# Expert stage re-pipelined across tiles: staggered PE, ACT and DVE steps, with two offset expert tables for grouped register loads

A Trainium2 kernel in raw Bass, reviewed for correctness before it was run.

## The reference

~~~python
import numpy as np
import jax
import jax.numpy as jnp
def _softmax(x, axis=-1):
    return jax.nn.softmax(x, axis=axis)
def _gelu(x):
    return jax.nn.gelu(x, approximate=True)
def _silu(x):
    return jax.nn.silu(x)
def _sigmoid(x):
    return jax.nn.sigmoid(x)
def _layernorm(x, axis=-1, eps=1e-05):
    m = jnp.mean(x, axis=axis, keepdims=True)
    v = jnp.var(x, axis=axis, keepdims=True)
    return (x - m) / jnp.sqrt(v + eps)
def _scatter_add(tgt, idx, src, axis=0):
    return tgt.at[idx].add(src)
def _segment_sum(src, seg, n):
    return jax.ops.segment_sum(src, seg, n)
kernel_name = 'mk_macaron_d1_jaxref_r8_c7bf56'
def setup_inputs(seed: int=0):
    np.random.seed(seed)
    _w = jnp.asarray
    def _L0_attn_setup():
        import jax, jax.numpy as jnp
        import numpy as np
        D_MODEL = 128
        D_STATE = 64
        HEADDIM = 64
        EXPAND = 2
        D_INNER = D_MODEL * EXPAND
        NHEADS = D_INNER // HEADDIM
        D_IN_PROJ = 2 * D_INNER + 2 * D_STATE + NHEADS
        BATCH, SEQLEN = (4, 512)
        def layernorm(x, w, b, eps=1e-05):
            mu = jnp.mean(x, axis=-1, keepdims=True)
            var = jnp.mean(jnp.square(x - mu), axis=-1, keepdims=True)
            return (x - mu) * jax.lax.rsqrt(var + eps) * w + b
        def _selective_scan(x_multi, A, Bm, Cm, dt):
            Bb, L, H, P = x_multi.shape
            N = Bm.shape[-1]
            dA = jnp.minimum(jnp.exp(dt * A[None, None, :]), 0.99)
            def step(h, inp):
                x_t, B_t, C_t, dA_t = inp
                dBx = jnp.einsum('bhp,bn->bhpn', x_t, B_t)
                h = jnp.clip(dA_t[:, :, None, None] * h + dBx, -10.0, 10.0)
                y_t = jnp.einsum('bn,bhpn->bhp', C_t, h)
                return (h, y_t)
            h0 = jnp.zeros((Bb, H, P, N), dtype=x_multi.dtype)
            xs = (jnp.moveaxis(x_multi, 1, 0), jnp.moveaxis(Bm, 1, 0), jnp.moveaxis(Cm, 1, 0), jnp.moveaxis(dA, 1, 0))
            _, y = jax.lax.scan(step, h0, xs)
            return jnp.moveaxis(y, 0, 1)
        key = jax.random.key(seed)
        ks = jax.random.split(key, 5)
        x = jax.random.normal(ks[0], (BATCH, SEQLEN, D_MODEL), dtype=jnp.float32)
        in_proj_w = jax.random.normal(ks[1], (D_IN_PROJ, D_MODEL), dtype=jnp.float32) * 0.5 * np.sqrt(2.0 / (D_IN_PROJ + D_MODEL))
        out_proj_w = jax.random.normal(ks[2], (D_MODEL, D_INNER), dtype=jnp.float32) * 0.5 * np.sqrt(2.0 / (D_MODEL + D_INNER))
        A_log = jnp.log(jnp.arange(1, NHEADS + 1, dtype=jnp.float32))
        dt_bias = jax.random.normal(ks[3], (NHEADS,), dtype=jnp.float32) * 0.01 + 0.1
        Dparam = jnp.ones((NHEADS,), dtype=jnp.float32)
        return {'x': x, 'in_proj_w': in_proj_w, 'out_proj_w': out_proj_w, 'A_log': A_log, 'dt_bias': dt_bias, 'Dparam': Dparam, 'ln_w': jnp.ones((D_INNER,), jnp.float32), 'ln_b': jnp.zeros((D_INNER,), jnp.float32), 'ni_w': jnp.ones((D_MODEL,), jnp.float32), 'ni_b': jnp.zeros((D_MODEL,), jnp.float32), 'no_w': jnp.ones((D_MODEL,), jnp.float32), 'no_b': jnp.zeros((D_MODEL,), jnp.float32)}
    _L0_attn_in = _L0_attn_setup()
    def _L0_ffn_setup():
        import jax, jax.numpy as jnp
        import numpy as np
        E, K, H, F, R = (8, 2, 128, 256, 64)
        B, S = (2, 256)
        key = jax.random.key(seed)
        k0, k1, k2, k3, k4 = jax.random.split(key, 5)
        return {'hidden_states': jax.random.normal(k0, (B, S, H), dtype=jnp.float32), 'W_A': jax.random.normal(k1, (E, R, H), dtype=jnp.float32) * 0.02, 'W_B': jax.random.normal(k2, (E, F, R), dtype=jnp.float32) * 0.02, 'W_up': jax.random.normal(k3, (E, F, H), dtype=jnp.float32) * 0.02, 'W_down': jax.random.normal(k4, (E, H, F), dtype=jnp.float32) * 0.02}
    _L0_ffn_in = _L0_ffn_setup()
    _d = {'L0_attn_x': _L0_attn_in['x'], 'L0_attn_in_proj_w': _L0_attn_in['in_proj_w'], 'L0_attn_out_proj_w': _L0_attn_in['out_proj_w'], 'L0_attn_A_log': _L0_attn_in['A_log'], 'L0_attn_dt_bias': _L0_attn_in['dt_bias'], 'L0_attn_Dparam': _L0_attn_in['Dparam'], 'L0_attn_ln_w': _L0_attn_in['ln_w'], 'L0_attn_ln_b': _L0_attn_in['ln_b'], 'L0_attn_ni_w': _L0_attn_in['ni_w'], 'L0_attn_ni_b': _L0_attn_in['ni_b'], 'L0_attn_no_w': _L0_attn_in['no_w'], 'L0_attn_no_b': _L0_attn_in['no_b'], 'L0_ffn_W_A': _L0_ffn_in['W_A'], 'L0_ffn_W_B': _L0_ffn_in['W_B'], 'L0_ffn_W_up': _L0_ffn_in['W_up'], 'L0_ffn_W_down': _L0_ffn_in['W_down']}
    _x0 = _d['L0_attn_x']
    _d['L0_attn_x'] = jax.random.normal(jax.random.fold_in(jax.random.key(seed), 1), (16, 512, 128), dtype=_x0.dtype)
    del _x0
    return _d
def reference(L0_attn_x, L0_attn_in_proj_w, L0_attn_out_proj_w, L0_attn_A_log, L0_attn_dt_bias, L0_attn_Dparam, L0_attn_ln_w, L0_attn_ln_b, L0_attn_ni_w, L0_attn_ni_b, L0_attn_no_w, L0_attn_no_b, L0_ffn_W_A, L0_ffn_W_B, L0_ffn_W_up, L0_ffn_W_down):
    def _L0_attn_ref(x, in_proj_w, out_proj_w, A_log, dt_bias, Dparam, ln_w, ln_b, ni_w, ni_b, no_w, no_b):
        import jax, jax.numpy as jnp
        import numpy as np
        D_MODEL = 128
        D_STATE = 64
        HEADDIM = 64
        EXPAND = 2
        D_INNER = D_MODEL * EXPAND
        NHEADS = D_INNER // HEADDIM
        D_IN_PROJ = 2 * D_INNER + 2 * D_STATE + NHEADS
        BATCH, SEQLEN = (4, 512)
        def layernorm(x, w, b, eps=1e-05):
            mu = jnp.mean(x, axis=-1, keepdims=True)
            var = jnp.mean(jnp.square(x - mu), axis=-1, keepdims=True)
            return (x - mu) * jax.lax.rsqrt(var + eps) * w + b
        def _selective_scan(x_multi, A, Bm, Cm, dt):
            Bb, L, H, P = x_multi.shape
            N = Bm.shape[-1]
            dA = jnp.minimum(jnp.exp(dt * A[None, None, :]), 0.99)
            def step(h, inp):
                x_t, B_t, C_t, dA_t = inp
                dBx = jnp.einsum('bhp,bn->bhpn', x_t, B_t)
                h = jnp.clip(dA_t[:, :, None, None] * h + dBx, -10.0, 10.0)
                y_t = jnp.einsum('bn,bhpn->bhp', C_t, h)
                return (h, y_t)
            h0 = jnp.zeros((Bb, H, P, N), dtype=x_multi.dtype)
            xs = (jnp.moveaxis(x_multi, 1, 0), jnp.moveaxis(Bm, 1, 0), jnp.moveaxis(Cm, 1, 0), jnp.moveaxis(dA, 1, 0))
            _, y = jax.lax.scan(step, h0, xs)
            return jnp.moveaxis(y, 0, 1)
        Bb, L, Dm = x.shape
        x_norm = layernorm(x, ni_w, ni_b)
        zxbcdt = jnp.einsum('bld,ed->ble', x_norm, in_proj_w)
        z = zxbcdt[..., :D_INNER]
        x_ssm = zxbcdt[..., D_INNER:2 * D_INNER]
        Bm = zxbcdt[..., 2 * D_INNER:2 * D_INNER + D_STATE]
        Cm = zxbcdt[..., 2 * D_INNER + D_STATE:2 * D_INNER + 2 * D_STATE]
        dt = zxbcdt[..., 2 * D_INNER + 2 * D_STATE:]
        dt = jnp.clip(jax.nn.softplus(dt + dt_bias[None, None, :]), 0.001, 0.1)
        A = -jnp.exp(A_log)
        x_multi = x_ssm.reshape(Bb, L, NHEADS, HEADDIM)
        y = _selective_scan(x_multi, A, Bm, Cm, dt)
        y = y + x_multi * Dparam[None, None, :, None]
        y = y.reshape(Bb, L, D_INNER)
        y = y * jax.nn.silu(z)
        y = layernorm(y, ln_w, ln_b)
        y = jnp.einsum('ble,de->bld', y, out_proj_w)
        y = jnp.clip(y, -10.0, 10.0)
        y = layernorm(y, no_w, no_b)
        return y
    def _L0_ffn_ref(hidden_states, W_A, W_B, W_up, W_down):
        import jax, jax.numpy as jnp
        import numpy as np
        E, K, H, F, R = (8, 2, 128, 256, 64)
        B, S = (2, 256)
        orig_shape = hidden_states.shape
        x = hidden_states.reshape(-1, orig_shape[-1])
        num_experts = W_A.shape[0]
        gate_hidden = jnp.einsum('nh,erh->ner', x, W_A)
        scores = jnp.sqrt(jnp.sum(gate_hidden * gate_hidden, axis=-1))
        topk_scores, topk_idx = jax.lax.top_k(scores, K)
        topk_w = jax.nn.softmax(topk_scores, axis=-1)
        w_full = jnp.sum(jax.nn.one_hot(topk_idx, num_experts, dtype=topk_w.dtype) * topk_w[..., None], axis=1)
        g = jnp.einsum('ner,efr->nef', gate_hidden, W_B)
        up = jnp.einsum('nh,efh->nef', x, W_up)
        y = jnp.einsum('nef,ehf->neh', jax.nn.silu(g) * up, W_down)
        out = jnp.einsum('neh,ne->nh', y, w_full)
        return out.reshape(orig_shape)
    x = L0_attn_x
    x = x + 0.5 * _L0_ffn_ref(_layernorm(x, axis=-1), L0_ffn_W_A, L0_ffn_W_B, L0_ffn_W_up, L0_ffn_W_down)
    x = x + _L0_attn_ref(_layernorm(x, axis=-1), L0_attn_in_proj_w, L0_attn_out_proj_w, L0_attn_A_log, L0_attn_dt_bias, L0_attn_Dparam, L0_attn_ln_w, L0_attn_ln_b, L0_attn_ni_w, L0_attn_ni_b, L0_attn_no_w, L0_attn_no_b)
    x = x + 0.5 * _L0_ffn_ref(_layernorm(x, axis=-1), L0_ffn_W_A, L0_ffn_W_B, L0_ffn_W_up, L0_ffn_W_down)
    return x
_drawn_inputs = setup_inputs
def setup_inputs(seed=0):
    import zlib
    import numpy as np
    out = dict(_drawn_inputs(seed))
    spreads = {'L0_attn_Dparam': (1.0, 0.2),
     'L0_attn_ln_w': (1.0, 0.2),
     'L0_attn_ln_b': (0.0, 0.1),
     'L0_attn_ni_w': (1.0, 0.2),
     'L0_attn_ni_b': (0.0, 0.1),
     'L0_attn_no_w': (1.0, 0.2),
     'L0_attn_no_b': (0.0, 0.1)}
    factors = {'L0_ffn_W_A': 8.0, 'L0_ffn_W_B': 8.0, 'L0_ffn_W_up': 8.0, 'L0_ffn_W_down': 8.0}
    for name, (base, spread) in spreads.items():
        noise = np.random.default_rng([zlib.crc32(name.encode()), seed]).standard_normal(out[name].shape)
        drawn = base * np.exp(spread * noise) if base else spread * noise
        out[name] = jnp.asarray(drawn.astype(out[name].dtype))
    for name, factor in factors.items():
        out[name] = (out[name] * factor).astype(out[name].dtype)
    return out
~~~

## The kernel before

This version passed the check below.

Parts that the change does not touch are left out, as marked.

~~~python
import numpy as np
import concourse.bass as bass
from concourse import mybir
from contextlib import ExitStack
F32 = mybir.dt.float32
BF16 = mybir.dt.bfloat16
I32 = mybir.dt.int32
U32 = mybir.dt.uint32
ALU = mybir.AluOpType
ACT = mybir.ActivationFunctionType
AX = mybir.AxisListType
P = 128
BATCH, SEQ, D = 16, 512, 128
TOK = BATCH * SEQ
TILES = TOK // P
GT = SEQ // P
GROUPS = TILES // GT
E, K2, R, F = 8, 2, 64, 256
INNER, STATE, HEADS, HD = 256, 64, 4, 64
REG = TOK + P
ETILES = TOK * K2 // P + E
SPARE = E * P
EPS = 1e-5
MAGIC = float(0x5F3759DF)
NZX = 2 * INNER
NBD = STATE + HEADS
CUM = GT * NBD
CARRY = 256
BLOCK = 16
STATE_MAX = 9.8
DECAY_MIN = -0.5
LOADS = 14
LOG_CAP = float(np.log(0.99))
C_ID, C_TRI, C_STRICT, C_LAST = 0, P, 2 * P, 3 * P
C_IOTA = 4 * P
C_REG = C_IOTA + E
C_PART = C_REG + E
C_ROW = C_PART + 1
C_N = C_ROW + ETILES
class Chain:
    def __init__(self, eng, sem):
        self.eng, self.sem, self.n = eng, sem, 0
    def __call__(self, ins):
        self.n += 1
        return ins.then_inc(self.sem, 1)
    def sync(self):
        self.eng.wait_ge(self.sem, self.n)
    def restart(self):
        self.sync()
        self.eng.sem_clear(self.sem)
        self.n = 0
def macaron(nc, x, consts, wA_T, wA, wB_T, wUp_T, wDn_T, in_T, out_T, vecs, dt_bias, A_log, Dparam,
            no_w, no_b, out, debug=None):
    ctx = ExitStack()
    with ctx:
        def sb(name, shape, dt=F32):
            return ctx.enter_context(nc.sbuf_tensor(name, shape, dt))
        def ps(name, shape=(P, 512), dt=F32):
            return ctx.enter_context(nc.psum_tensor(name, list(shape), dt))
        def sem(name):
            return ctx.enter_context(nc.semaphore(name))
        xg = [nc.dram_tensor(f"rows_by_expert{n}", (E * REG + SPARE, D), F32).ap() for n in range(2)]
        yg = [nc.dram_tensor(f"expert_results{n}", (ETILES * P, D), F32).ap() for n in range(2)]
        X = sb("X", [P, TILES, D])
        X2 = sb("X2", [P, TILES, D])
        cst = sb("cst", [P, C_N])
        WAT = sb("WAT", [P, E * R])
        work = sb("work", [P, 5, GT, INNER])
        wide = work[:, :, :, :].rearrange("p k t n -> p (k t n)")
        WBT, WA = wide[0:R, 0:E * F], wide[0:R, E * F:E * (F + D)]
        WUG = sb("WUG", [P, E, 2 * F])
        WDT = sb("WDT", [P, E, 2, D])
        WIN = sb("WIN", [P, NZX + NBD + STATE])
        WOUT = sb("WOUT", [P, 2, D])
        ident, tri = cst[:, C_ID:C_ID + P], cst[:, C_TRI:C_TRI + P]
        lastrow = cst[:, C_LAST:C_LAST + P]
        strict_bf = sb("strict_bf", [P, P], BF16)
# ... lines 78 to 86 left out
        now, nob = sb("now", [P, D]), sb("nob", [P, D])
        OH = sb("OH", [P, TILES * K2, E], BF16)
        SLOT = sb("SLOT", [P, TILES * K2])
        W12s = [sb(f"W12_{n}", [P, TILES, K2]) for n in range(2)]
        base = sb("base", [P, GT + 1, E])
        xn = sb("xn", [P, 4, GT, D])
        xT = sb("xT", [P, GT, P])
        sq = sb("sq", [P, GT, E * R])
        ss, sc = sb("ss", [P, GT, E]), sb("sc", [P, GT, E])
        nt1, nt2 = sb("nt1", [P, GT * E]), sb("nt2", [P, GT * E])
        mx, mi = sb("mx", [P, GT, 8]), sb("mi", [P, GT, 8], U32)
        mif = sb("mif", [P, GT, K2])
        pre = sb("pre", [P, GT, E])
        pick = sb("pick", [P, GT * K2, E])
        slot_u = [sb(f"slot_u{q}", [P, GT * K2], U32) for q in range(4)]
        slot_g = [sb(f"slot_g{n}", [P, GT * K2], U32) for n in range(2)]
        ediff, eexp, den = sb("ediff", [P, GT]), sb("eexp", [P, GT]), sb("den", [P, GT])
        st = sb("st", [P, GT, 6])
        mv = sb("mv", [P, GT, 2])
        lnv, lnr = sb("lnv", [P, GT]), sb("lnr", [P, GT])
        cnt, cnt_i, ntl, tend = sb("cnt", [P, E]), sb("cnt_i", [P, E], I32), sb("ntl", [P, E]), sb("tend", [P, E])
        toff, tadj = sb("toff", [P, E]), sb("tadj", [P, E])
        below = sb("below", [P, ETILES, E])
        row_f, exp_f = sb("row_f", [P, ETILES]), sb("exp_f", [P, ETILES])
        tab_row, tab_exp = sb("tab_row", [P, ETILES], I32), sb("tab_exp", [P, ETILES], I32)
        zidx = sb("zidx", [P, E], U32)
        xr = sb("xr", [P, 4, D])
        xrT = sb("xrT", [P, 2, P])
        sg = sb("sg", [P, 2, F])
        hh = sb("hh", [P, 2, F])
        hT = sb("hT", [P, 2, 2, P])
        yo = sb("yo", [P, 4, D])
        G = sb("G", [P, 2, GT * K2, D])
        SLOTU = sb("SLOTU", [P, TILES * K2], U32)
        fin = sb("fin", [P, 2, GT, D])
        x1g, xh = sb("x1g", [P, GT, D]), sb("xh", [P, GT, D])
        xhT = sb("xhT", [P, GT, P])
        BTs, CTs = sb("BTs", [STATE, GT, P]), sb("CTs", [STATE, GT, P])
        Bt, Binf = sb("Bt", [P, GT, STATE]), sb("Binf", [P, GT])
        dt_e, dt_z, dt_q, dt_p, decay = [sb(n, [P, GT, HEADS]) for n in ("dt_e", "dt_z", "dt_q", "dt_p", "decay")]
        e_cum, e_neg, e_end, h_cum = [sb(n, [P, GT, HEADS]) for n in ("e_cum", "e_neg", "e_end", "h_cum")]
        Gm = sb("Gm", [P, GT, P])
        th, zs, xd, xw, yb = [work[:, k] for k in range(5)]
        Wb = sb("Wb", [P, GT, INNER], BF16)
        S = sb("S", [STATE, 2, INNER])
        kmax, bnd = sb("kmax", [P, HEADS]), sb("bnd", [P, GT, HEADS])
        ok_state, ok_decay = sb("ok_state", [P, GT, HEADS]), sb("ok_decay", [P, GT, HEADS])
        yT = sb("yT", [P, 2, GT, P])
        ob = sb("ob", [P, GT, D])
        state_u = sb("state_u", [P, 2, 2, STATE])
        state, step_u = state_u[:, 0], state_u[:, 1]
        ok_all, flag = sb("ok_all", [P, 1]), sb("flag", [P, 1], I32)
        X_, X2_ = X[:, :, :].rearrange("p n d -> p (n d)"), X2[:, :, :].rearrange("p n d -> p (n d)")
        OH_ = OH[:, :, :].rearrange("p n e -> p (n e)")
        W12_ = [w[:, :, :].rearrange("p n c -> p (n c)") for w in W12s]
        WUG_ = WUG[:, :, :].rearrange("p e f -> p (e f)")
        WDT_ = WDT[:, :, :, :].rearrange("p e c d -> p (e c d)")
        B = [ps(f"bank{n}") for n in range(8)]
# ... lines 145 to 151 left out
        passed = sem("passed")
        def wait_on(eng, semaphore, value):
            eng.wait_ge(semaphore, value)
            eng.sem_inc(passed, 1)
        def rsqrt(ch, dst, src, tmp):
            ch(v.tensor_scalar(dst.bitcast(I32), src.bitcast(I32), -0.5, MAGIC, ALU.mult, ALU.add))
            for _ in range(3):
                ch.sync()
# ... lines 160 to 175 left out
        def norm_apply(t, dst, src):
            return v.tensor_scalar(dst, src, mv[:, t, 0:1], lnr[:, t:t + 1], ALU.subtract, ALU.mult)
        def tiles_of(arr, g):
            return [arr[:, bass.ds((g * GT + t) * D, D)] for t in range(GT)]
        def route_sems(n, slots):
            names = ("rows_ready", "rowsT_made", "rowsT_ready", "gate_made", "squared", "squares_used",
                     "chosen", "ranked", "diff_ready", "diff_exp", "placed")
            sems = {k: sem(f"gate{n}_{k}") for k in names}
            sems["n"] = min(n, 2) - 1
            sems["scattered"] = [sem(f"gate{n}_scattered{q}") for q in range(slots)]
            return sems
        def route_credits(r):
            v.sem_inc(r["squared"], 2)
# ... lines 189 to 195 left out
        def route_choose(ch, r, g, q, bank):
# ... lines 197 to 236 left out
            for c in range(K2):
                oh = OH_[:, bass.ds(g * (GT * K2 * E), GT * K2 * E)].rearrange("p (t c e) -> p t c e", c=K2, e=E)
                ch(v.tensor_tensor(pick[:, :, :].rearrange("p (t c) e -> p t c e", c=K2)[:, :, c, :], oh[:, :, c, :],
                                   pre[:, :, :], ALU.mult))
            ch.sync()
            slots = SLOT[:, bass.ds(g * (GT * K2), GT * K2)]
            ch(v.tensor_reduce(slots, pick[:, :, :], AX.X, ALU.add))
            ch.sync()
            v.tensor_copy(slot_u[q][:, :], slots).then_inc(r["placed"], 1)
        def route_pe_gate(r, g, q):
            pe.wait_ge(r["rowsT_ready"], g)
            for t in range(GT):
                pe.wait_ge(r["rows_ready"], g * GT + (t + 1))
                last = pe.transpose(B[0][:, t * P:(t + 1) * P], xn[:, q, t, :], ident)
            last.then_inc(r["rowsT_made"], 1)
            pe.wait_ge(r["rowsT_ready"], g + 1)
            for t in range(GT):
                pe.wait_ge(r["squared"], g * GT + (t + 1))
                pe.matmul(B[1 + t % 2][:, :], xT[:, t, :], WAT[:, :], start=True, stop=True)\
                    .then_inc(r["gate_made"], 1)
        def route_pe_rank(r, g, bank):
            pe.wait_ge(r["chosen"], g + 1)
            pe.wait_ge(r["placed"], g)
            oh = OH_[:, bass.ds(g * (GT * K2 * E), GT * K2 * E)].rearrange("p (t c e) -> p t c e", c=K2, e=E)
            for at, w in ((0, strict_bf), (GT * E, ones_bf)):
                for c in range(K2):
                    last = pe.matmul(bank[:, at:at + GT * E], w[:, :], oh[:, :, c, :], start=c == 0, stop=c == K2 - 1)
            last.then_inc(r["ranked"], 1)
        def route_act(r, g):
            act.wait_ge(r["rowsT_made"], g + 1)
            act.wait_ge(r["gate_made"], g * GT)
            act.activation(xT[:, :, :].rearrange("p t k -> p (t k)"), B[0][:, :], ACT.Copy).then_inc(r["rowsT_ready"], 1)
            for t in range(GT):
                act.wait_ge(r["gate_made"], g * GT + (t + 1))
# ... lines 271 to 275 left out
        def route_pool(r, n, g, q):
            wait_on(pool, r["placed"], g + 1)
            for t in range(GT):
                for c in range(K2):
                    i = t * K2 + c
                    pool.indirect_dma_start(xg[n], bass.IndirectOffsetOnAxis(ap=slot_u[q][:, i:i + 1], axis=0),
                                            xn[:, q, t, :], None).then_inc(r["scattered"][q], 16)
        def tables(ch, tab_ready, zidx_ready, slots_ready):
            reg = cst[:, C_REG:C_REG + E]
            ch(v.tensor_scalar(zidx[:, :], base[:, 0, :], cst[:, C_PART:C_PART + 1], None, ALU.add))
            ch(v.tensor_tensor(cnt[:, :], base[:, 0, :], reg, ALU.subtract))
            ch.sync()
            v.sem_inc(zidx_ready, 1)
            ch(v.tensor_scalar(cnt_i[:, :], cnt[:, :], float(P - 1), None, ALU.add))
            ch.sync()
            ch(v.tensor_scalar(cnt_i[:, :], cnt_i[:, :], 7, None, ALU.arith_shift_right))
            ch.sync()
            ch(v.tensor_copy(ntl[:, :], cnt_i[:, :]))
            ch.sync()
            ch(v.tensor_copy(tend[:, 0:1], ntl[:, 0:1]))
            ch.sync()
            for e in range(1, E):
                ch(v.tensor_tensor(tend[:, e:e + 1], tend[:, e - 1:e], ntl[:, e:e + 1], ALU.add))
                ch.sync()
            ch(v.tensor_tensor(toff[:, :], tend[:, :], ntl[:, :], ALU.subtract))
            ch(v.tensor_scalar(tadj[:, :], ntl[:, :], -float(P), float(REG), ALU.mult, ALU.add))
            ch.sync()
            ch(v.scalar_tensor_tensor(out=toff[:, :], in0=toff[:, :], scalar=float(P), in1=reg, op0=ALU.mult, op1=ALU.subtract))
            rows = cst[:, C_ROW:C_ROW + ETILES]
            ch(v.tensor_scalar(row_f[:, :], rows, 1.0 / P, None, ALU.mult))
            ch.sync()
            ch(v.tensor_tensor(below[:, :, :], row_f[:, :].unsqueeze(2).broadcast_to([P, ETILES, E]),
                               tend[:, :].unsqueeze(1).broadcast_to([P, ETILES, E]), ALU.is_ge))
            ch.sync()
            ch(v.tensor_reduce(exp_f[:, :], below[:, :, :], AX.X, ALU.add))
            ch.sync()
            ch(v.tensor_tensor(below[:, :, :], below[:, :, :], tadj[:, :].unsqueeze(1).broadcast_to([P, ETILES, E]), ALU.mult))
            ch.sync()
            ch(v.tensor_reduce(row_f[:, :], below[:, :, :], AX.X, ALU.add))
            ch(v.tensor_scalar(tab_exp[:, :], exp_f[:, :], float(E - 1), None, ALU.min))
            ch.sync()
            ch(v.tensor_tensor(tab_row[:, :], row_f[:, :], rows, ALU.add))
            ch.sync()
            v.sem_inc(tab_ready, 1)
            n = TILES * K2
            ch(v.tensor_tensor(below[:, 0:n, :], OH[:, :, :], toff[:, :].unsqueeze(1).broadcast_to([P, n, E]), ALU.mult))
            ch.sync()
            ch(v.tensor_reduce(row_f[:, 0:n], below[:, 0:n, :], AX.X, ALU.add))
            ch.sync()
            ch(v.tensor_tensor(SLOTU[:, :], SLOT[:, :], row_f[:, 0:n], ALU.add))
            ch.sync()
            v.sem_inc(slots_ready, 1)
        def sweep(n, zidx_ready, swept):
            pool.wait_ge(zidx_ready, 1)
            for e in range(E):
                pool.indirect_dma_start(xg[n], bass.IndirectOffsetOnAxis(ap=zidx[:, e:e + 1], axis=0),
                                        zeros[:, 0, :], None).then_inc(swept, 16)
        def expert_sems(n):
            names = ("rowsT_made", "rowsT_ready", "ug_made", "silu_ready", "h_ready", "hT_made", "hT_ready",
                     "y_made", "y_ready")
            sems = {k: sem(f"ex{n}_{k}") for k in names}
            sems["in"] = [sem(f"ex{n}_in{u}") for u in range(4)]
            sems["stored"] = [sem(f"ex{n}_stored{u}") for u in range(4)]
            return sems
        def slots4(u):
            return slice(u, u + 1)
        def expert_pe_T(s, j, u, turn, first):
            pe.wait_ge(s["in"][u], (turn + 1) * 16)
            if not first:
                pe.wait_ge(s["rowsT_ready"], j - 1)
            pe.transpose(B[u % 2][:, 0:P], xr[:, u, :], ident).then_inc(s["rowsT_made"], 1)
        def expert_pe_up(s, j, u, first, eid):
            pe.wait_ge(s["rowsT_ready"], j + 1)
            if not first:
                pe.wait_ge(s["h_ready"], j - 1)
            pe.matmul(B[2 + u % 2][:, :], xrT[:, u % 2, :], WUG_[:, bass.ds(eid * (2 * F), 2 * F)], start=True, stop=True)\
                .then_inc(s["ug_made"], 1)
        def expert_pe_down(s, j, u, first, eid):
            pe.wait_ge(s["h_ready"], j + 1)
            if not first:
                pe.wait_ge(s["hT_ready"], j - 1)
            for c in range(2):
                last = pe.transpose(B[4 + u % 2][:, c * P:(c + 1) * P], hh[:, u % 2, c * P:(c + 1) * P], ident)
            last.then_inc(s["hT_made"], 1)
            pe.wait_ge(s["hT_ready"], j + 1)
            if not first:
                pe.wait_ge(s["y_ready"], j - 1)
            for c in range(2):
                last = pe.matmul(B[6 + u % 2][:, 0:D], hT[:, u % 2, c, :], WDT_[:, bass.ds(eid * (2 * D) + c * D, D)],
                                 start=c == 0, stop=c == 1)
            last.then_inc(s["y_made"], 1)
        def turns_of_tiles(eng, step):
            turns = ETILES // 4
            for u in range(4):
                step(u, u, 0, u < 2, False)
            with eng.Fori(1, turns - 1) as turn:
                for u in range(4):
                    step(turn * 4 + u, u, turn, False, False)
            for u in range(4):
                step((turns - 1) * 4 + u, u, turns - 1, False, u == 3)
        def experts_pe(s, tab_ready):
            pe.wait_ge(tab_ready, 1)
            eid = {}
            def step(j, u, turn, first, last):
                if isinstance(j, int) and j == 0:
                    expert_pe_T(s, 0, 0, 0, True)
                if u == 0:
                    for w in range(4):
                        pe.reg_load(regs[4 + w] if False else regs[w], tab_exp[0:1, bass.ds(j + w, 1)])
                eid[u] = pe.snap(regs[u], min_val=0, max_val=E - 1)
                if not last:
                    nu = (u + 1) % 4
                    expert_pe_T(s, j + 1, nu, turn + (u == 3), isinstance(j, int) and j + 1 < 2)
                expert_pe_up(s, j, u, first, eid[u])
                if not (isinstance(j, int) and j == 0):
                    pass
                expert_pe_down(s, j, u, first, eid[u])
            regs = [pe.alloc_register(f"expert{n_unique[0]}_{w}") for w in range(4)]
            n_unique[0] += 1
            turns_of_tiles(pe, step)
        n_unique = [0]
        def experts_act(s):
            def step(j, u, turn, first, last):
                act.wait_ge(s["ug_made"], j + 1)
                if not first:
                    act.wait_ge(s["h_ready"], j - 1)
                act.activation(sg[:, u % 2, :], B[2 + u % 2][:, F:2 * F], ACT.Silu).then_inc(s["silu_ready"], 1)
                act.wait_ge(s["y_made"], j + 1)
                act.wait_ge(s["stored"][u], turn * 16)
                act.activation(yo[:, u, :], B[6 + u % 2][:, 0:D], ACT.Copy).then_inc(s["y_ready"], 1)
            turns_of_tiles(act, step)
        def experts_dve(s):
            def step(j, u, turn, first, last):
                v.wait_ge(s["rowsT_made"], j + 1)
                if not first:
                    v.wait_ge(s["ug_made"], j - 1)
                v.tensor_copy(xrT[:, u % 2, :], B[u % 2][:, 0:P]).then_inc(s["rowsT_ready"], 1)
                v.wait_ge(s["silu_ready"], j + 1)
                if not first:
                    v.wait_ge(s["hT_made"], j - 1)
                v.tensor_tensor(hh[:, u % 2, :], sg[:, u % 2, :], B[2 + u % 2][:, 0:F], ALU.mult).then_inc(s["h_ready"], 1)
                v.wait_ge(s["hT_made"], j + 1)
                if not first:
                    v.wait_ge(s["y_made"], j - 1)
                v.tensor_copy(hT[:, u % 2, :, :].rearrange("p c k -> p (c k)"), B[4 + u % 2][:, 0:2 * P])\
                    .then_inc(s["hT_ready"], 1)
            turns_of_tiles(v, step)
        def experts_sp(s, n, r, tab_ready, swept, slots):
            for q in range(slots):
                sp.wait_ge(r["scattered"][q], 16 * GT * K2 * (GROUPS // slots))
            sp.wait_ge(swept, 16 * E)
            sp.wait_ge(zeroed[n], 16)
            sp.wait_ge(tab_ready, 1)
            def step(j, u, turn, first, last):
                row = sp.value_load(tab_row[0:1, bass.ds(j, 1)], min_val=0, max_val=E * REG + SPARE - P)
                if not (isinstance(turn, int) and turn == 0):
                    sp.wait_ge(s["rowsT_made"], j - 3)
                sp.dma_start(xr[:, u, :], xg[n][bass.ds(row, P), :]).then_inc(s["in"][u], 16)
            turns_of_tiles(sp, step)
        def experts_pool(s, n):
            def step(j, u, turn, first, last):
                pool.wait_ge(s["y_ready"], j + 1)
                pool.dma_start(yg[n][bass.ds(j * P, P), :], yo[:, u, :]).then_inc(s["stored"][u], 16)
            turns_of_tiles(pool, step)
        def all_stored(eng, s):
            for u in range(4):
                eng.wait_ge(s["stored"][u], 16 * (ETILES // 4))
        def gather(n, g, q, own, gathered, own_sem=None):
            pool.tensor_copy(slot_g[q][:, :], SLOTU[:, bass.ds(g * (GT * K2), GT * K2)]).then_inc(own_sem or pool_own, 1)
            wait_on(pool, own_sem or pool_own, own)
            for i in range(GT * K2):
                pool.indirect_dma_start(G[:, q, i, :], None, yg[n],
                                        bass.IndirectOffsetOnAxis(ap=slot_g[q][:, i:i + 1], axis=0)).then_inc(gathered, 16)
        def combine(ch, n, g, q, srcs, dst):
            for c in range(K2):
                for t in range(GT):
                    w = W12_[n][:, bass.ds(g * (GT * K2) + (t * K2 + c), 1)]
                    ch(v.scalar_tensor_tensor(out=dst[t], in0=G[:, q, t * K2 + c, :], scalar=w,
                                              in1=srcs[t] if c == 0 else dst[t], op0=ALU.mult, op1=ALU.add))
                ch.sync()
        def per_head(a):
            return a.unsqueeze(2).broadcast_to([a.shape[0], HEADS, HD])
        def heads(a):
            return a.rearrange("p (h c) -> p h c", c=HD)
        m = {k: sem(f"mix_{k}") for k in (
            "combined", "xh_ready", "xhT_made", "xhT_ready", "bd_made", "bcT_made", "bcT_ready", "dt_in", "dt_exp",
            "decay_ready", "cum_made", "exps_ready", "zx_made", "tanh_ready", "xw_ready", "cb_made", "Gm_ready",
            "Binf_ready", "wb_ready", "state_made", "S_ready", "y_made", "y_used", "bound_ready", "carry_made",
            "yn_ready", "ynT_made", "yT_ready", "o_made", "o_used")}
        gathered_m = sem("gathered_m")
        def mix_dve(ch, g, c, before, general=False):
            v.wait_ge(gathered_m, (c + 1) * (16 * GT * K2))
            combine(ch, 0, g, 0, tiles_of(X_, g), [x1g[:, t, :] for t in range(GT)])
# ... lines 469 to 478 left out
            ch.sync()
            ch(v.tensor_scalar(dt_e[:, :, :], dt_e[:, :, :], 20.0, None, ALU.min))
            ch.sync()
            v.sem_inc(m["dt_in"], 1)
            ch(v.tensor_copy(Bt[:, :, :], bd[:, :, 0:STATE]))
            ch.sync()
            ch(v.tensor_reduce(Binf[:, :], Bt[:, :, :], AX.X, ALU.max, apply_absolute_value=True))
            ch.sync()
            v.sem_inc(m["Binf_ready"], 1)
            v.wait_ge(m["dt_exp"], c + 1)
            ch(v.tensor_scalar(dt_e[:, :, :], dt_p[:, :, :], 0.12, None, ALU.min))
            ch.sync()
            ch(v.tensor_scalar(dt_q[:, :, :], dt_e[:, :, :], 2.0, None, ALU.add))
            ch.sync()
            ch(v.reciprocal(dt_q[:, :, :], dt_q[:, :, :]))
# ... lines 494 to 505 left out
            ch.sync()
            ch(v.tensor_scalar(dt_p[:, :, :], dt_p[:, :, :], 0.001, 0.1, ALU.max, ALU.min))
            ch.sync()
            ch(v.tensor_tensor(dt_p[:, :, :], dt_p[:, :, :], nAb[:, :].unsqueeze(1).broadcast_to([P, GT, HEADS]), ALU.mult))
            ch.sync()
            if general:
                general_dve(ch, g, c)
            else:
                chunks_dve(ch, c)
            norm_stats(ch, [yb[:, t, :] for t in range(GT)])
# ... lines 516 to 518 left out
            v.wait_ge(m["o_made"], c + 1)
            ch(v.tensor_scalar(ob[:, :, :].rearrange("p t d -> p (t d)"), B[6][:, :], 10.0, -10.0, ALU.min, ALU.max))
            ch.sync()
            v.sem_inc(m["o_used"], 1)
# ... lines 523 to 562 left out
        def chunk(ch, c, t):
            n = c * GT + (t + 1)
            bank = B[4 + t % 2]
            if t < GT - 1:
# ... lines 567 to 574 left out
                v.sem_inc(m["S_ready"], 1)
            v.wait_ge(m["y_made"], n)
            ch(v.tensor_reduce(kmax[:, :], heads(bank[:, INNER:2 * INNER]), AX.X, ALU.max))
            ch(v.tensor_tensor(heads(yb[:, t, :]), heads(bank[:, 0:INNER]), per_head(h_cum[:, t, :]), ALU.mult))
# ... lines 579 to 590 left out
            if t == GT - 1:
                ch.sync()
        def mix_pe(r, g, c, rank_before, general=False):
            pe.wait_ge(r["rowsT_ready"], g)
            for t in range(GT):
                pe.wait_ge(m["xh_ready"], c * GT + (t + 1))
# ... lines 597 to 624 left out
        def chunks_pe(c):
# ... lines 626 to 636 left out
            for t in range(GT):
# ... lines 638 to 652 left out
                if t > 0:
                    pe.wait_ge(m["S_ready"], c * (GT - 1) + t)
                    last = pe.matmul(bank[:, 0:INNER], CTs[:, t, :], S[:, (t - 1) % 2, :], start=False, stop=True)
                last.then_inc(m["y_made"], 1)
                if t < GT - 1:
                    pe.wait_ge(m["bound_ready"], n)
                    pe.matmul(B[1][:, CARRY:CARRY + HEADS], lastrow, decay[:, t, :], start=True, stop=True)\
                        .then_inc(m["carry_made"], 1)
        def project(t):
            pe.matmul(B[2 + t % 2][:, :], xhT[:, t, :], WIN[:, 0:NZX], start=True, stop=True).then_inc(m["zx_made"], 1)
        def mix_act(c, exp_before, general=False):
            act.wait_ge(m["xhT_made"], c + 1)
            act.activation(xhT[:, :, :].rearrange("p t k -> p (t k)"), B[0][:, :], ACT.Identity,
# ... lines 666 to 668 left out
            act.activation(BTs[:, :, :].rearrange("p t k -> p (t k)"), B[4][0:STATE, :], ACT.Copy)
            act.activation(CTs[:, :, :].rearrange("p t k -> p (t k)"), B[5][0:STATE, :], ACT.Copy).then_inc(m["bcT_ready"], 1)
            act.wait_ge(m["dt_in"], c + 1)
            act.activation(dt_p[:, :, :], dt_e[:, :, :], ACT.Exp).then_inc(m["dt_exp"], 1)
# ... lines 673 to 702 left out
        bc_rows = nc.dram_tensor("bc_rows", (1, SEQ * 2 * STATE), F32).ap()
# ... lines 704 to 708 left out
        def general_dve(ch, g, c):
# ... lines 710 to 731 left out
            with v.Fori(0, SEQ // BLOCK) as blk:
                wait_on(v, gen["block_in"], g * (16 * SEQ // BLOCK) + (blk * 16 + 16))
                with v.Fori(0, BLOCK) as tt:
                    def over_n(a):
                        return a[:, :, bass.ds(blk * BLOCK + tt, 1)].broadcast_to([P, 2, STATE])
                    def over_c(at):
                        return bc_all[:, bass.ds(tt * (2 * STATE) + at, STATE)].unsqueeze(1).broadcast_to([P, 2, STATE])
                    ch(v.tensor_tensor(step_u, over_c(0), over_n(xs_T), ALU.mult))
# ... lines 740 to 750 left out
            v.sem_inc(gen["scanned"], 1)
            v.wait_ge(gen["y_made"], g + 1)
            for t in range(GT):
                ch(v.tensor_scalar(yb[:, t, :], B[4 + t // 2][:, (t % 2) * INNER:(t % 2 + 1) * INNER], 0.5, None, ALU.mult))
# ... lines 755 to 759 left out
        def general_pe(c):
            g = c - GROUPS
            pe.wait_ge(m["o_used"], c)
            for t in range(GT):
                last = pe.matmul(B[6][:, t * STATE:(t + 1) * STATE], xhT[:, t, :],
                                 WIN[:, NZX + NBD:NZX + NBD + STATE], start=True, stop=True)
            last.then_inc(gen["c_made"], 1)
            pe.wait_ge(gen["log_ready"], g + 1)
            pe.wait_ge(m["bcT_ready"], c + 1)
            for t in range(GT):
# ... lines 770 to 772 left out
                for k in range(2):
                    part = slice(k * P, (k + 1) * P)
                    pe.transpose(B[4 + k][:, t * P:(t + 1) * P], xw[:, t, part], ident)
                    last = pe.transpose(B[k][:, t * P:(t + 1) * P], th[:, t, part], ident)
            last.then_inc(gen["T_made"], 1)
            pe.wait_ge(gen["scanned"], g + 1)
            for t in range(GT):
                for k in range(2):
                    at = (t % 2) * INNER + k * P
                    last = pe.transpose(B[4 + t // 2][:, at:at + P], ys_T[:, k, t * P:(t + 1) * P], ident)
            last.then_inc(gen["y_made"], 1)
        def general_act(c):
            g = c - GROUPS
# ... lines 786 to 789 left out
        def general_sp(g):
# ... lines 791 to 794 left out
            with sp.Fori(0, SEQ // BLOCK) as blk:
                sp.wait_ge(gen["block_used"], g * (SEQ // BLOCK) + blk)
                sp.dma_start(bc_all, bc_rows[:, bass.ds(blk * (BLOCK * 2 * STATE), BLOCK * 2 * STATE)]
                             .broadcast_to([P, BLOCK * 2 * STATE])).then_inc(gen["block_in"], 16)
        def flagged(eng):
            eng.wait_ge(gen["flag_ready"], 1)
            return eng.value_load(flag[0:1, 0:1], min_val=0, max_val=1) > 0
        r1 = route_sems(1, 4)
        e1 = expert_sems(1)
# ... lines 804 to 809 left out
        def _(_e):
# ... lines 811 to 814 left out
            for k in range(4):
                part = slice(k * TILES // 4, (k + 1) * TILES // 4)
                sp.dma_start(X[:, part, :], x.rearrange("(n p) d -> p n d", p=P)[:, part, :]).then_inc(loaded_x[k], 16)
            sp.dma_start(WUG[:, :, 0:F], wUp_T).then_inc(loaded, 16)
# ... lines 819 to 823 left out
                sp.dma_start(dst[:, :], src.broadcast_to([P, src.shape[1]])).then_inc(loaded, 16)
            sp.wait_ge(prepared, 1)
            for n in range(2):
                sp.dma_start(xg[n][E * REG:E * REG + SPARE, :].rearrange("(p n) d -> p n d", p=P), zeros[:, :, :])\
                    .then_inc(zeroed[n], 16)
            experts_sp(e1, 0, r1, tab1, swept[0], 4)
            with sp.If(flagged(sp)):
                with sp.Fori(0, GROUPS) as g:
                    general_sp(g)
            experts_sp(e2, 1, r2, tab2, swept[1], 1)
            with sp.Fori(0, GROUPS // 2) as turn:
                for q in range(2):
                    g = turn * 2 + q
                    sp.wait_ge(combined_f, g + 3)
                    sp.dma_start(out[bass.ds(g * SEQ, SEQ), :].rearrange("(t p) d -> p t d", p=P), fin[:, q, :, :])\
                        .then_inc(stored_f[q], 16)
            for q in range(2):
                sp.wait_ge(stored_f[q], 16 * (GROUPS // 2))
        @block.vector
        def _(_e):
            ch = Chain(v, dve_own)
            ch(v.memset(zeros[:, :, :], 0.0))
            ch(v.memset(ones_bf[:, :], 1.0))
            ch(v.memset(ones[:, :], 1.0))
            v.wait_ge(loaded, 16 * LOADS)
            v.wait_ge(A_exp, 1)
            ch(v.tensor_copy(strict_bf[:, :], cst[:, C_STRICT:C_STRICT + P]))
            ch(v.tensor_copy(tri_bf[:, :], tri))
            ch(v.tensor_copy(base[:, 0, :], cst[:, C_REG:C_REG + E]))
            ch.sync()
            ch(v.tensor_scalar(nAb[:, :], nAb[:, :], -1.0, None, ALU.mult))
            ch(v.tensor_scalar(Dh[:, :], Dh[:, :], 0.5, None, ALU.mult))
            ch(v.memset(ok_state[:, :, :], 1.0))
            ch(v.memset(ok_decay[:, :, :], 1.0))
            ch.sync()
            ch(v.tensor_copy(heads(Dbc[:, :]), per_head(Dh[:, :])))
            route_credits(r1)
            route_credits(r2)
            route_credits(r3)
            ch.restart()
            v.sem_inc(prepared, 1)
            for e in range(E):
                v.wait_ge(wab_ready, e + 1)
                v.tensor_copy(WUG[:, e, F:2 * F], B[4 + e % 4][:, 0:F]).then_inc(wab_kept, 1)
            for k in range(4):
                v.wait_ge(loaded_x[k], 16)
            route_norm(ch, r1, 0, 0, 0, tiles_of(X_, 0))
            def turn_of_groups(turn, last):
                for q in range(4):
                    g = turn * 4 + q
                    if not (last and q == 3):
                        route_norm(ch, r1, g + 1, (q + 1) % 4, turn + (q == 3), tiles_of(X_, g + 1))
                    route_choose(ch, r1, g, q, B[3])
                    ch.restart()
            ch.restart()
            with v.Fori(0, GROUPS // 4 - 1) as turn:
                turn_of_groups(turn, False)
            turn_of_groups(GROUPS // 4 - 1, True)
            tables(ch, tab1, zidx1, slots1)
            ch.restart()
            experts_dve(e1)
            ch(v.tensor_copy(base[:, 0, :], cst[:, C_REG:C_REG + E]))
            ch.sync()
            mix_dve(ch, 0, 0, lambda: None)
            route_norm(ch, r2, 0, 0, 0, tiles_of(X2_, 0))
            ch.restart()
# ... lines 890 to 895 left out
            ch.sync()
            ch(v.tensor_reduce(ok_all[:, :], bnd[:, :, :].rearrange("p t h -> p (t h)"), AX.X, ALU.min))
            ch.sync()
            v.sem_inc(gen["flag_sum"], 1)
            v.wait_ge(gen["flag_sum"], 2)
            ch(v.tensor_scalar(flag[:, :], B[7][:, 0:1], P - 0.5, None, ALU.is_lt))
            ch.restart()
            v.sem_inc(gen["flag_ready"], 1)
            with v.If(flagged(v)):
# ... lines 905 to 907 left out
                again = Chain(v, dve_own)
                mix_dve(again, 0, GROUPS, lambda: None, True)
                route_norm(again, r3, 0, 0, 0, tiles_of(X2_, 0))
                again.restart()
                with v.Fori(1, GROUPS) as g:
                    mix_dve(again, g, g + GROUPS, lambda: route_choose(again, r3, g - 1, 0, B[1]), True)
                    route_norm(again, r3, g, 0, g, tiles_of(X2_, g))
                    again.restart()
# ... lines 916 to 930 left out
        def _(_e):
# ... lines 932 to 950 left out
            pe.wait_ge(gen["flag_sum"], 1)
            pe.matmul(B[7][:, 0:1], ones[:, :], ok_all[:, :], start=True, stop=True).then_inc(gen["flag_sum"], 1)
            with pe.If(flagged(pe)):
                mix_pe(r3, 0, GROUPS, lambda: None, True)
# ... lines 955 to 1014 left out
def kernel(**inputs):
# ... lines 1016 to 1053 left out
    args = [nc.dram_tensor(n, v.shape, F32, kind="ExternalInput").ap() for n, v in arrays.items()]
    args.append(nc.dram_tensor("out", (TOK, D), F32, kind="ExternalOutput").ap())
# ... lines 1056 to 1059 left out
~~~

## The change

The expert loop is software-pipelined so that PE does not stall on each tile's chain. In step `j`, PE transposes the rows of tile `j+2`, runs the up projection of tile `j+1`, transposes the hidden values of tile `j` and runs the down projection of tile `j-1`, with ACT and DVE staggered to match. The expert table is stored twice, shifted by 3 and by 1, so that one aligned load of four registers per turn serves each of the up and down stages. The first and last tiles are peeled with static indices.

~~~diff
--- before.py
+++ after.py
@@ -107,9 +107,10 @@
         cnt, cnt_i, ntl, tend = sb("cnt", [P, E]), sb("cnt_i", [P, E], I32), sb("ntl", [P, E]), sb("tend", [P, E])
         toff, tadj = sb("toff", [P, E]), sb("tadj", [P, E])
         below = sb("below", [P, ETILES, E])
         row_f, exp_f = sb("row_f", [P, ETILES]), sb("exp_f", [P, ETILES])
-        tab_row, tab_exp = sb("tab_row", [P, ETILES], I32), sb("tab_exp", [P, ETILES], I32)
+        tab_row = sb("tab_row", [P, ETILES], I32)
+        tab_up, tab_down = sb("tab_up", [P, ETILES + 4], I32), sb("tab_down", [P, ETILES + 4], I32)
         zidx = sb("zidx", [P, E], U32)
         xr = sb("xr", [P, 4, D])
         xrT = sb("xrT", [P, 2, P])
         sg = sb("sg", [P, 2, F])
@@ -311,9 +312,10 @@
             ch.sync()
             ch(v.tensor_tensor(below[:, :, :], below[:, :, :], tadj[:, :].unsqueeze(1).broadcast_to([P, ETILES, E]), ALU.mult))
             ch.sync()
             ch(v.tensor_reduce(row_f[:, :], below[:, :, :], AX.X, ALU.add))
-            ch(v.tensor_scalar(tab_exp[:, :], exp_f[:, :], float(E - 1), None, ALU.min))
+            ch(v.tensor_scalar(tab_up[:, 3:3 + ETILES], exp_f[:, :], float(E - 1), None, ALU.min))
+            ch(v.tensor_scalar(tab_down[:, 1:1 + ETILES], exp_f[:, :], float(E - 1), None, ALU.min))
             ch.sync()
             ch(v.tensor_tensor(tab_row[:, :], row_f[:, :], rows, ALU.add))
             ch.sync()
             v.sem_inc(tab_ready, 1)
@@ -333,91 +335,120 @@
         def expert_sems(n):
             names = ("rowsT_made", "rowsT_ready", "ug_made", "silu_ready", "h_ready", "hT_made", "hT_ready",
                      "y_made", "y_ready")
             sems = {k: sem(f"ex{n}_{k}") for k in names}
+            sems["n"] = n
             sems["in"] = [sem(f"ex{n}_in{u}") for u in range(4)]
             sems["stored"] = [sem(f"ex{n}_stored{u}") for u in range(4)]
             return sems
-        def slots4(u):
-            return slice(u, u + 1)
-        def expert_pe_T(s, j, u, turn, first):
-            pe.wait_ge(s["in"][u], (turn + 1) * 16)
-            if not first:
-                pe.wait_ge(s["rowsT_ready"], j - 1)
-            pe.transpose(B[u % 2][:, 0:P], xr[:, u, :], ident).then_inc(s["rowsT_made"], 1)
-        def expert_pe_up(s, j, u, first, eid):
-            pe.wait_ge(s["rowsT_ready"], j + 1)
-            if not first:
-                pe.wait_ge(s["h_ready"], j - 1)
-            pe.matmul(B[2 + u % 2][:, :], xrT[:, u % 2, :], WUG_[:, bass.ds(eid * (2 * F), 2 * F)], start=True, stop=True)\
-                .then_inc(s["ug_made"], 1)
-        def expert_pe_down(s, j, u, first, eid):
-            pe.wait_ge(s["h_ready"], j + 1)
-            if not first:
-                pe.wait_ge(s["hT_ready"], j - 1)
-            for c in range(2):
-                last = pe.transpose(B[4 + u % 2][:, c * P:(c + 1) * P], hh[:, u % 2, c * P:(c + 1) * P], ident)
-            last.then_inc(s["hT_made"], 1)
-            pe.wait_ge(s["hT_ready"], j + 1)
-            if not first:
-                pe.wait_ge(s["y_ready"], j - 1)
-            for c in range(2):
-                last = pe.matmul(B[6 + u % 2][:, 0:D], hT[:, u % 2, c, :], WDT_[:, bass.ds(eid * (2 * D) + c * D, D)],
-                                 start=c == 0, stop=c == 1)
-            last.then_inc(s["y_made"], 1)
         def turns_of_tiles(eng, step):
             turns = ETILES // 4
             for u in range(4):
-                step(u, u, 0, u < 2, False)
+                step(u, u, 0)
             with eng.Fori(1, turns - 1) as turn:
                 for u in range(4):
-                    step(turn * 4 + u, u, turn, False, False)
+                    step(turn * 4 + u, u, turn)
             for u in range(4):
-                step((turns - 1) * 4 + u, u, turns - 1, False, u == 3)
+                step((turns - 1) * 4 + u, u, turns - 1)
+        def exists(j, ahead):
+            return not isinstance(j, int) or 0 <= j + ahead < ETILES
+        def used(eng, semaphore, j, ahead):
+            if not isinstance(j, int) or j + ahead >= 2:
+                eng.wait_ge(semaphore, j + (ahead - 1))
         def experts_pe(s, tab_ready):
+            regs = {k: [pe.alloc_register(f"expert{s['n']}_{k}{w}") for w in range(4)] for k in ("up", "down")}
+            def rows_T(j, u, turn, ahead):
+                at = (u + ahead) % 4
+                pe.wait_ge(s["in"][at], (turn + (u + ahead) // 4) * 16 + 16)
+                used(pe, s["rowsT_ready"], j, ahead)
+                pe.transpose(B[at % 2][:, 0:P], xr[:, at, :], ident).then_inc(s["rowsT_made"], 1)
+            def up(j, u, ahead, expert):
+                at = (u + ahead) % 2
+                pe.wait_ge(s["rowsT_ready"], j + (ahead + 1))
+                used(pe, s["h_ready"], j, ahead)
+                pe.matmul(B[2 + at][:, :], xrT[:, at, :], WUG_[:, bass.ds(expert * (2 * F), 2 * F)], start=True, stop=True)\
+                    .then_inc(s["ug_made"], 1)
+            def hidden_T(j, u):
+                pe.wait_ge(s["h_ready"], j + 1)
+                used(pe, s["hT_ready"], j, 0)
+                for k in range(2):
+                    last = pe.transpose(B[4 + u % 2][:, k * P:(k + 1) * P], hh[:, u % 2, k * P:(k + 1) * P], ident)
+                last.then_inc(s["hT_made"], 1)
+            def down(j, u, behind, expert):
+                at = (u - behind) % 2
+                pe.wait_ge(s["hT_ready"], j + (1 - behind))
+                used(pe, s["y_ready"], j, -behind)
+                for k in range(2):
+                    last = pe.matmul(B[6 + at][:, 0:D], hT[:, at, k, :],
+                                     WDT_[:, bass.ds(expert * (2 * D) + k * D, D)], start=k == 0, stop=k == 1)
+                last.then_inc(s["y_made"], 1)
+            def expert_of(k, u):
+                return pe.snap(regs[k][u], min_val=0, max_val=E - 1)
+            def step(j, u, turn):
+                if isinstance(j, int) and j == 0:
+                    pe.reg_load(regs["up"][3], tab_up[0:1, 3:4])
+                    rows_T(0, 0, 0, 0)
+                    rows_T(0, 0, 0, 1)
+                    up(0, 0, 0, expert_of("up", 3))
+                if u == 0:
+                    pe.reg_load(regs["up"], tab_up[0:1, bass.ds(j + 4, 4)])
+                    pe.reg_load(regs["down"], tab_down[0:1, bass.ds(j, 4)])
+                if exists(j, 2):
+                    rows_T(j, u, turn, 2)
+                if exists(j, 1):
+                    up(j, u, 1, expert_of("up", u))
+                hidden_T(j, u)
+                if exists(j, -1):
+                    down(j, u, 1, expert_of("down", u))
+                if isinstance(j, int) and j == ETILES - 1:
+                    pe.reg_load(regs["down"][0], tab_down[0:1, ETILES:ETILES + 1])
+                    down(j, u, 0, expert_of("down", 0))
             pe.wait_ge(tab_ready, 1)
-            eid = {}
-            def step(j, u, turn, first, last):
+            turns_of_tiles(pe, step)
+        def experts_act(s):
+            def silu(j, u, ahead):
+                at = (u + ahead) % 2
+                act.wait_ge(s["ug_made"], j + (ahead + 1))
+                used(act, s["h_ready"], j, ahead)
+                act.activation(sg[:, at, :], B[2 + at][:, F:2 * F], ACT.Silu).then_inc(s["silu_ready"], 1)
+            def keep_y(j, u, turn, behind):
+                at = (u - behind) % 4
+                act.wait_ge(s["y_made"], j + (1 - behind))
+                if not isinstance(turn, int) or (turn > 0 and not (turn == 1 and u < behind)):
+                    act.wait_ge(s["stored"][at], (turn + (u - behind) // 4) * 16)
+                act.activation(yo[:, at, :], B[6 + at % 2][:, 0:D], ACT.Copy).then_inc(s["y_ready"], 1)
+            def step(j, u, turn):
                 if isinstance(j, int) and j == 0:
-                    expert_pe_T(s, 0, 0, 0, True)
-                if u == 0:
-                    for w in range(4):
-                        pe.reg_load(regs[4 + w] if False else regs[w], tab_exp[0:1, bass.ds(j + w, 1)])
-                eid[u] = pe.snap(regs[u], min_val=0, max_val=E - 1)
-                if not last:
-                    nu = (u + 1) % 4
-                    expert_pe_T(s, j + 1, nu, turn + (u == 3), isinstance(j, int) and j + 1 < 2)
-                expert_pe_up(s, j, u, first, eid[u])
-                if not (isinstance(j, int) and j == 0):
-                    pass
-                expert_pe_down(s, j, u, first, eid[u])
-            regs = [pe.alloc_register(f"expert{n_unique[0]}_{w}") for w in range(4)]
-            n_unique[0] += 1
-            turns_of_tiles(pe, step)
-        n_unique = [0]
-        def experts_act(s):
-            def step(j, u, turn, first, last):
-                act.wait_ge(s["ug_made"], j + 1)
-                if not first:
-                    act.wait_ge(s["h_ready"], j - 1)
-                act.activation(sg[:, u % 2, :], B[2 + u % 2][:, F:2 * F], ACT.Silu).then_inc(s["silu_ready"], 1)
-                act.wait_ge(s["y_made"], j + 1)
-                act.wait_ge(s["stored"][u], turn * 16)
-                act.activation(yo[:, u, :], B[6 + u % 2][:, 0:D], ACT.Copy).then_inc(s["y_ready"], 1)
+                    silu(0, 0, 0)
+                if exists(j, 1):
+                    silu(j, u, 1)
+                if exists(j, -1):
+                    keep_y(j, u, turn, 1)
+                if isinstance(j, int) and j == ETILES - 1:
+                    keep_y(j, u, turn, 0)
             turns_of_tiles(act, step)
         def experts_dve(s):
-            def step(j, u, turn, first, last):
-                v.wait_ge(s["rowsT_made"], j + 1)
-                if not first:
-                    v.wait_ge(s["ug_made"], j - 1)
-                v.tensor_copy(xrT[:, u % 2, :], B[u % 2][:, 0:P]).then_inc(s["rowsT_ready"], 1)
-                v.wait_ge(s["silu_ready"], j + 1)
-                if not first:
-                    v.wait_ge(s["hT_made"], j - 1)
-                v.tensor_tensor(hh[:, u % 2, :], sg[:, u % 2, :], B[2 + u % 2][:, 0:F], ALU.mult).then_inc(s["h_ready"], 1)
+            def keep_rows_T(j, u, ahead):
+                at = (u + ahead) % 2
+                v.wait_ge(s["rowsT_made"], j + (ahead + 1))
+                used(v, s["ug_made"], j, ahead)
+                v.tensor_copy(xrT[:, at, :], B[at][:, 0:P]).then_inc(s["rowsT_ready"], 1)
+            def hidden(j, u, ahead):
+                at = (u + ahead) % 2
+                v.wait_ge(s["silu_ready"], j + (ahead + 1))
+                used(v, s["hT_made"], j, ahead)
+                v.tensor_tensor(hh[:, at, :], sg[:, at, :], B[2 + at][:, 0:F], ALU.mult).then_inc(s["h_ready"], 1)
+            def step(j, u, turn):
+                if isinstance(j, int) and j == 0:
+                    keep_rows_T(0, 0, 0)
+                    keep_rows_T(0, 0, 1)
+                    hidden(0, 0, 0)
+                if exists(j, 2):
+                    keep_rows_T(j, u, 2)
+                if exists(j, 1):
+                    hidden(j, u, 1)
                 v.wait_ge(s["hT_made"], j + 1)
-                if not first:
-                    v.wait_ge(s["y_made"], j - 1)
+                used(v, s["y_made"], j, 0)
                 v.tensor_copy(hT[:, u % 2, :, :].rearrange("p c k -> p (c k)"), B[4 + u % 2][:, 0:2 * P])\
                     .then_inc(s["hT_ready"], 1)
             turns_of_tiles(v, step)
         def experts_sp(s, n, r, tab_ready, swept, slots):
@@ -425,16 +456,16 @@
                 sp.wait_ge(r["scattered"][q], 16 * GT * K2 * (GROUPS // slots))
             sp.wait_ge(swept, 16 * E)
             sp.wait_ge(zeroed[n], 16)
             sp.wait_ge(tab_ready, 1)
-            def step(j, u, turn, first, last):
+            def step(j, u, turn):
                 row = sp.value_load(tab_row[0:1, bass.ds(j, 1)], min_val=0, max_val=E * REG + SPARE - P)
                 if not (isinstance(turn, int) and turn == 0):
                     sp.wait_ge(s["rowsT_made"], j - 3)
                 sp.dma_start(xr[:, u, :], xg[n][bass.ds(row, P), :]).then_inc(s["in"][u], 16)
             turns_of_tiles(sp, step)
         def experts_pool(s, n):
-            def step(j, u, turn, first, last):
+            def step(j, u, turn):
                 pool.wait_ge(s["y_ready"], j + 1)
                 pool.dma_start(yg[n][bass.ds(j * P, P), :], yo[:, u, :]).then_inc(s["stored"][u], 16)
             turns_of_tiles(pool, step)
         def all_stored(eng, s):
@@ -844,8 +875,10 @@
             ch = Chain(v, dve_own)
             ch(v.memset(zeros[:, :, :], 0.0))
             ch(v.memset(ones_bf[:, :], 1.0))
             ch(v.memset(ones[:, :], 1.0))
+            for tab in (tab_up, tab_down):
+                ch(v.memset(tab[:, :], 0))
             v.wait_ge(loaded, 16 * LOADS)
             v.wait_ge(A_exp, 1)
             ch(v.tensor_copy(strict_bf[:, :], cst[:, C_STRICT:C_STRICT + P]))
             ch(v.tensor_copy(tri_bf[:, :], tri))
~~~

## The check

The check is the build for the chip, then a run in the instruction-level simulator with its race detector on. The run must end, and the outputs must be finite and agree with the reference within bounds. The ways it can end:

A. it passes
B. a data race: two accesses to the same memory (SBUF, PSUM or DRAM) that nothing orders, a PSUM bank conflict among them
C. a semaphore race: a wait that different increments can meet, or an increment or clear that is not ordered with a wait and can change what the wait sees
D. deadlock or hang: instructions wait on each other for ever, whether the build finds the cycle, the simulator stops, or the run times out
E. NaN or inf turns up in an output or on the way
F. wrong values: finite, but they differ from the reference by more than the check allows
G. a read of memory that was never written or still holds another tile's data, or an access out of bounds
H. the build refuses the kernel: no space, an operand or instruction that the hardware rules do not allow, or a check of the builder such as low-precision accumulation
I. the chip stops the program with an error

## The review, before the run

Constants: `ETILES` = 8192·2/128 + 8 = 136, so there are 34 turns. Turn 0 and turn 33 are peeled and `Fori(1, 33)` covers j = 4..131.

**Trip counts.** PE transposes tiles 0, 1 and 2 at j = 0, then j+2 up to j = 133, which gives 136. The up stage runs tile 0, then j+1 up to j = 134, also 136. The down stage runs j-1 from j = 1, plus tile 135 at the end, 136. `silu`, `keep_y`, `keep_rows_T` and `hidden` mirror these counts. `exists` is always true for a dynamic j, and j ≤ 131 makes that correct.

**PSUM reuse.** `used` waits for `j + (ahead - 1)`, meaning the tile two earlier has been consumed.
- B[0]/B[1]: the transpose of j+2 waits `rowsT_ready` ≥ j+1, so the copy of tile j is done.
- B[2]/B[3]: up of j+1 waits `h_ready` ≥ j, so `hidden` of j-1 is done. That step itself followed `silu` of j-1, so ACT and DVE do not meet in the bank.
- B[4]/B[5]: `hidden_T` of j waits `hT_ready` ≥ j-1.
- B[6]/B[7]: down of j-1 waits `y_ready` ≥ j-2, so tile j-3 is out. The final down of 135 waits 134, so tile 133 is out.
- Entry is behind `pe.wait_ge(tab_ready, 1)`, as before.

**SBUF reuse.**
- `xrT`: the copy of j+2 waits `ug_made` ≥ j+1.
- `sg`: `silu` of j+1 waits `h_ready` ≥ j.
- `hh`: `hidden` of j+1 waits `hT_made` ≥ j.
- `hT`: the copy of j waits `y_made` ≥ j-1.
- `xr`: SP still waits `rowsT_made` ≥ j-3. PE waits `(turn + (u + ahead) // 4) * 16 + 16`; at u = 2 this correctly moves to the next turn's load of slot 0.
- `yo`: at u = 0, `(u - 1) // 4` is -1, so tile (turn-1)·4+3 waits (turn-1)·16 on slot 3, the number of earlier stores there. At turn 1 that is a wait for 0, which is right.

**Deadlock.** At start PE issues T0 and T1, and up 0 needs only DVE's first copy. DVE then copies tile 1 and reaches `hidden` 0, which needs `silu` 0 after up 0. DVE's copy of tile 2 needs T2, which PE issues before `hidden_T` 0. In steady state each PE wait on DVE or ACT in step j needs their work from step j-1 or earlier. DVE's step j needs PE's earlier part of step j and `silu` of j+1. No cycle appears. At the tail, `keep_y` 134 and 135 follow down 134 and 135.

**Expert indices.** `tab_up[3 + j]` and `tab_down[1 + j]` hold tile j's expert. Loading `tab_up[j0+4 .. j0+7]` gives register u the expert of j0+u+1. Loading `tab_down[j0 .. j0+3]` gives j0+u-1. Tile 0 uses `tab_up[3]`. Tile 135 uses `tab_down[136]`, loaded after register 0's earlier use. The highest read is `tab_up[139]` in a table of 140 columns. The unassigned ends are zeroed by the new memsets. Every register whose value is used is snapped after its load and before its rewrite.

**Table ordering.** Both table writes follow the sync on `exp_f` and precede `v.sem_inc(tab_ready, 1)`. The late read of `tab_down[136]` precedes the last `y_made`. That increment leads through ACT, the stores and the gathers to the mixing stage, well before the second `tables` call rewrites it.

**Space and names.** The change adds 576 bytes per partition. A tally of the shown tiles, with an estimate for the omitted ones, is near 207,000 bytes; the Trainium skill's SBUF page leaves about 208 KiB (212,992). Register names take `s['n']`, which the semaphore names already require to be distinct.

**Numerics.** The operations on each tile and their order are unchanged.

**Least trusted place.** `pe.reg_load(regs["up"], tab_up[0:1, bass.ds(j + 4, 4)])` passes a list of four registers where the old code loaded one at a time. PE also takes 16 named registers instead of 8, and about twice as many snaps. The shown code cannot prove that the builder takes this form, but the shifted tables are designed around it.

A 85%, B 3%, C 1%, D 2%, E 0.5%, F 2%, G 1%, H 5%, I 0.5%

Forecast: A

## The result

The version passed the check.

## Why

The result shows that the version builds, ends, passes the race detector and agrees with the reference. No version with a part left out is shown, so every slip below is not run. `ETILES` is 136, in 34 turns of four.

**Counts.** Each stage handles 136 tiles on both sides of its semaphore. The j = 0 prologues supply what runs ahead: two transposes, one up projection, one `silu`, two row copies and one `hidden`. `exists` stops the stages that run ahead at the end, and the `ETILES - 1` branches add the last `down` and `keep_y`.

**Row slots.** `(turn + (u + ahead) // 4) * 16 + 16` carries into the next turn. At u = 2 with `ahead` 2 the slot is 0 and the load wanted is the next turn's. Without the carry, the previous load of slot 0 would meet the wait. PE could then transpose old rows, or rows still being written.

**Result slots.** `(turn + (u - behind) // 4) * 16` relies on floor division giving -1 at u = 0. At turn 1, u = 0, ACT keeps tile 3 in slot 3 and waits for 0. With plain `turn * 16` it would wait for 16 on `stored[3]`. In code order this wait stands before the `keep_y` of tile 3. The Pool store of tile 3 stands behind `pool.wait_ge(s["y_ready"], j + 1)`, which that same `keep_y` must raise. ACT would wait for Pool and Pool for ACT, for ever.

**Expert tables.** Tile j's expert is in `tab_up[3 + j]` and `tab_down[1 + j]`.
- Loading from `j + 4` gives register u the expert of tile j0+u+1. Loading from `j` gives j0+u-1. These match `up(j, u, 1, ...)` and `down(j, u, 1, ...)`.
- A shift wrong by one would give finite wrong values wherever neighbouring tiles have different experts.
- The last `down` reloads register 0 from `tab_down[136]`, where tile 135 was written.
- Column 0 of `tab_down` and column 139 of `tab_up` are loaded but never assigned by `tables`. `ch(v.memset(tab[:, :], 0))` writes them, and no matmul uses those two values. Without the memsets the loads would read unwritten memory.

**Two-deep buffers.** `eng.wait_ge(semaphore, j + (ahead - 1))` asks that the tile two earlier in the same half has been used. Much of this is also implied by other waits. For example, the transpose of j+2 needs the copy of tile j, and the up projection of tile j one step earlier already waited for that copy. The pass therefore does not show that each such wait is needed.

**No cycle.** In step j of the steady loop, PE's waits on DVE and ACT need only work from their step j-1 or earlier. DVE and ACT in step j need PE's step j. DVE's `hidden` also needs ACT's `silu` of the same step, and ACT's wait on DVE is for an earlier step. Two peeled steps differ. In step 0 PE waits for DVE's first row copies and for `hidden` of tile 0. Those need ACT's first `silu` and PE work issued before the waits. The last `down` waits for the hT copy of tile 135 in DVE's final step. That copy needs `hidden_T` of tile 135, which PE issues earlier in the same step, so it resolves.

**Build.** Passing settles that `pe.reg_load` takes a list of four registers, that the registers suffice and that the space fits.

**Not settled.** The second `tables` call and Pool's program are in omitted lines. The order of the first pass's last table read, `tab_down[136]`, against the rewrite is therefore supported by the pass, not by the printed lines alone. The earlier PE table loads stand before `hidden_T` of tile 135, which DVE's last expert step waits for. Whether the new order is faster is not shown either.

## On a chip

The pass says nothing about the speed of this order on a chip, and nothing shown measures it. The Trainium skill's PSUM page says that two engines on one bank and quadrant at once raise an error and can corrupt data without any stall. A chip run therefore depends on the same semaphores that order PE, ACT and DVE here, and no chip run is shown.

## The review in hindsight

The forecast was right. The deciding steps were the index arithmetic: "at u = 2 this correctly moves to the next turn's load of slot 0", the -1 from floor division for `yo`, and the table offsets, checked up to column 139 of 140. These are places where a stagger can go wrong, and each was closed with numbers.

Two places are thinner than they read. The tail of the deadlock paragraph covers only `keep_y`. It skips the last `down`, whose wait for the hT copy of tile 135 is on DVE work of the same step. That wait is safe because `hidden_T` of tile 135 comes first.

The claim that the late read of `tab_down[136]` leads "through ACT, the stores and the gathers to the mixing stage" passes through Pool's program, whose calls are in omitted lines. It was stated as closed without saying so.

The doubt about `reg_load` with a list was fairly placed and priced as a build risk. The build accepted it.

## What to carry to other kernels

When a loop is re-staggered so that stages work on tiles ahead or behind, recount each stage from prologue to tail. Then recompute every slot number together with the turn its wait belongs to. Floor division at the wrap decides whether a wait means the right reuse, an old one, or one that can never come. Where a shifted table is loaded in groups, check both its offset and its unassigned end columns, since a load may touch entries that no stage uses.
